# A change to a kernel

A Trainium2 kernel in Tile. Each change is traced through the code before it is run; then its result is given, and at the end why.

## The inputs

From the reference program:

~~~python
kernel_name = 'mk_seq_postln_d1_jaxref_r8_c759ae'
_drawn_inputs = setup_inputs
def setup_inputs(seed: int=0):
    np.random.seed(seed)
    _w = jnp.asarray
    def _L0_attn_setup():
        import jax, jax.numpy as jnp
        import numpy as np
        D_MODEL = 128
        N_HEADS = 16
        WINDOW = 32
        SEQ = 512
        BATCH = 1
        NEG_INF = -1e+30
        key = jax.random.key(seed)
        ks = jax.random.split(key, 5)
        scale = 0.02
        inp = {'x': jax.random.normal(ks[0], (BATCH, SEQ, D_MODEL), jnp.float32)}
        for i, name in enumerate(['Wq', 'Wk', 'Wv', 'Wo']):
            inp[name] = jax.random.normal(ks[1 + i], (D_MODEL, D_MODEL), jnp.float32) * scale
        for name in ['bq', 'bk', 'bv', 'bo']:
            inp[name] = jnp.zeros((D_MODEL,), jnp.float32)
        return inp
    _L0_attn_in = _L0_attn_setup()
    def _L0_ffn_setup():
        import jax, jax.numpy as jnp
        import numpy as np
        B, S, D, E, F, TOP_K = (4, 256, 128, 8, 512, 2)
        key = jax.random.key(seed)
        k0, k1, k2, k3 = jax.random.split(key, 4)
        init = lambda k, shape, fan: (jax.random.normal(k, shape, jnp.float32) / np.sqrt(fan)).astype(jnp.float32)
        return {'x': jax.random.normal(k0, (B, S, D), jnp.float32), 'gate_w': init(k1, (D, E), D), 'w1': init(k2, (E, D, F), D), 'b1': jnp.zeros((E, F), jnp.float32), 'w2': init(k3, (E, F, D), F), 'b2': jnp.zeros((E, D), jnp.float32)}
    _L0_ffn_in = _L0_ffn_setup()
    _d = {'L0_attn_x': _L0_attn_in['x'], 'L0_attn_Wq': _L0_attn_in['Wq'], 'L0_attn_bq': _L0_attn_in['bq'], 'L0_attn_Wk': _L0_attn_in['Wk'], 'L0_attn_bk': _L0_attn_in['bk'], 'L0_attn_Wv': _L0_attn_in['Wv'], 'L0_attn_bv': _L0_attn_in['bv'], 'L0_attn_Wo': _L0_attn_in['Wo'], 'L0_attn_bo': _L0_attn_in['bo'], 'L0_ffn_gate_w': _L0_ffn_in['gate_w'], 'L0_ffn_w1': _L0_ffn_in['w1'], 'L0_ffn_b1': _L0_ffn_in['b1'], 'L0_ffn_w2': _L0_ffn_in['w2'], 'L0_ffn_b2': _L0_ffn_in['b2']}
    _x0 = _d['L0_attn_x']
    _d['L0_attn_x'] = jax.random.normal(jax.random.fold_in(jax.random.key(seed), 1), (32, 256, 128), dtype=_x0.dtype)
    del _x0
    return _d
def setup_inputs(seed=0):
    import zlib
    import numpy as np
    out = dict(_drawn_inputs(seed))
    spreads = {'L0_attn_bq': (0.0, 0.8),
     'L0_attn_bk': (0.0, 0.8),
     'L0_attn_bv': (0.0, 0.1),
     'L0_attn_bo': (0.0, 0.1),
     'L0_ffn_b1': (0.0, 0.1),
     'L0_ffn_b2': (0.0, 0.1)}
    factors = {'L0_attn_Wq': 7.801, 'L0_attn_Wk': 7.443}
    for name, (base, spread) in spreads.items():
        noise = np.random.default_rng([zlib.crc32(name.encode()), seed]).standard_normal(out[name].shape)
        drawn = base * np.exp(spread * noise) if base else spread * noise
        out[name] = jnp.asarray(drawn.astype(out[name].dtype))
    for name, factor in factors.items():
        out[name] = (out[name] * factor).astype(out[name].dtype)
    return out
~~~

## The kernel

This version passes the check below. Parts that the changes do not touch are left out, as marked.

~~~python
import heapq
import math
from contextlib import ExitStack
import concourse.bass as bass
import concourse.tile as tile
from concourse import mybir
from concourse.bass import ts
from concourse.masks import make_identity
from concourse._compat import with_exitstack
F32 = mybir.dt.float32
BF16 = mybir.dt.bfloat16
I32 = mybir.dt.int32
SP = mybir.EngineType.SP
PE = mybir.EngineType.PE
ACT = mybir.EngineType.Activation
DVE = mybir.EngineType.DVE
POOL = mybir.EngineType.Pool
AFTER = mybir.DependencyInfo(mybir.DependencyClass.Sync, mybir.DependencyReason.DATA)
AF = mybir.ActivationFunctionType
ALU = mybir.AluOpType
AX = mybir.AxisListType
PSUM = bass.MemoryType.PSUM
P = 128
TB = 512
NT = TB // P
W = 32
NEG = -1.0e30
EPS = 1e-5
SEGMENTS = (12, 4)
RMAX = 21
UNIT = 8.14
DUE = dict(
# ... lines 33 to 35 left out
    gather=31.35,
# ... lines 37 to 40 left out
    select=2.37,
# ... lines 42 to 48 left out
SWITCH = -0.26
ROUNDS = (1, 2, 3, 4, 5, 6, 7, 8, 9, 10, 11, 12, 13, 14, 15, 16)
ROUND_DUE = 31.65
PACE = dict(
    PE=1.145,
    ACT=1.063,
    DVE=1.282,
    POOL=1.033,
    SP=0.803,
)
ROUND = 1.5 * 2.0**23
def bcast(ap, axis, n):
    ap = ap.unsqueeze(axis)
    shape = list(ap.shape)
    shape[axis] = n
    return ap.to_broadcast(shape)
class Plan:
    LATENCY = {PE: 0.3, ACT: 0.15, DVE: 0.06, POOL: 0.15, SP: 0.05}
    PACE = {PE: PACE["PE"], ACT: PACE["ACT"], DVE: PACE["DVE"], POOL: PACE["POOL"], SP: PACE["SP"]}
    def __init__(self, **units):
        self.free = dict(units)
        self.stages, self.by_key = [], {}
    def add(self, key, costs, run, needs=(), due=0.0, takes=(), gives=(), rest=(), table=None, wait=0.0):
        g = dict(
            key=key, costs=costs, run=run, needs=list(needs), due=due, takes=takes, gives=gives,
            rest=rest,
            table=table, wait=wait, n=len(self.stages), then=[],
        )
        self.stages.append(g)
        self.by_key[key] = g
    def order(self):
# ... lines 80 to 86 left out
        def later(t, what, x):
            nonlocal count
            count += 1
            heapq.heappush(coming, (t, count, what, x))
# ... lines 91 to 93 left out
        while coming:
# ... lines 95 to 112 left out
            for e in engines:
# ... lines 114 to 135 left out
                if g["rest"]:
                    later(now + cost, "rest", g)
                later(now + cost + self.LATENCY[e] + g["wait"], "end", g)
        stuck = {g["key"]: g["takes"] for r in ready.values() for g in r}
        assert len(out) == len(self.stages), (stuck, self.free)
# ... lines 141 to 160 left out
):
    nc = tc.nc
    B, S, D = x.shape
    E, _, F = w1.shape
    H = 16
    HD = D // H
    HG = P // W
    NG = H // HG
    NB = S // W
    NBLK = B * S // TB
    FC = F // P
    DE = D + E
    WC = F + FC * D + FC + D
    SCALE = 1.0 / math.sqrt(HD)
    xf = x.rearrange("b s d -> (b s) d").rearrange("(n j p) d -> n p j d", j=NT, p=P)
    of = out.rearrange("b s d -> (b s) d").rearrange("(n j p) d -> n p j d", j=NT, p=P)
    const = ctx.enter_context(tc.tile_pool(name="const", bufs=1))
    io = ctx.enter_context(tc.tile_pool(name="io", bufs=3))
    p1 = ctx.enter_context(tc.tile_pool(name="p1", bufs=1))
    p2 = ctx.enter_context(tc.tile_pool(name="p2", bufs=2))
    p3 = ctx.enter_context(tc.tile_pool(name="p3", bufs=3))
    small = ctx.enter_context(tc.tile_pool(name="small", bufs=3))
    keep = ctx.enter_context(tc.tile_pool(name="keep", bufs=1))
    wpool = ctx.enter_context(tc.tile_pool(name="wpool", bufs=6))
    dram = ctx.enter_context(tc.tile_pool(name="dram", bufs=1, space=bass.MemoryType.DRAM))
    ps_s = ctx.enter_context(tc.tile_pool(name="ps_s", bufs=1, space=PSUM))
    ps_m = ctx.enter_context(tc.tile_pool(name="ps_m", bufs=1, space=PSUM))
    ps_h = ctx.enter_context(tc.tile_pool(name="ps_h", bufs=2, space=PSUM))
    ps_y = ctx.enter_context(tc.tile_pool(name="ps_y", bufs=1, space=PSUM))
    segs = []
    for n in SEGMENTS:
        R = n * TB // P + 2
        nt = E * R + E
        segs.append(dict(
            first=sum(g["n"] for g in segs), n=n, R=R, nt=nt,
            xs=dram.tile([nt * P, D], F32, name=f"xs_{len(segs)}"),
            ys=dram.tile([nt * P, D], I32, name=f"ys_{len(segs)}"),
            scatters=[], reads=[], writes=[],
        ))
    seg_of = [g for g in segs for _ in range(g["n"])]
    assert len(seg_of) == NBLK
    xt = {}
    def load_x(i):
        xt[i] = io.tile([P, NT, D], F32, tag="x", name=f"x_{i}")
        nc.sync.dma_start(xt[i], xf[i])
    load_x(0)
    NR = E * FC + 4
    rows = const.tile([NR, P], F32, name="rows")
# ... lines 209 to 212 left out
    wq_sb = const.tile([P, D], F32, name="wq_sb")
    wk_sb = const.tile([P, D], F32, name="wk_sb")
    wv_sb = const.tile([P, D], F32, name="wv_sb")
    wog = const.tile([P, DE], F32, name="wog")
    gate_sb = const.tile([P, E], F32, name="gate_sb")
    for t, src in ((wq_sb, Wq), (wk_sb, Wk), (wv_sb, Wv), (wog[:, 0:D], Wo), (gate_sb, gate_w)):
        nc.sync.dma_start(t, src)
    wcat = dram.tile([E, P, WC], F32, name="wcat")
# ... lines 221 to 227 left out
    ident = const.tile([P, DE], F32, name="ident")
    make_identity(nc, ident[:, 0:P])
    idn = ident[:, 0:P]
    qm4 = const.tile([P, NG, HG], F32, name="qm4")
# ... lines 232 to 234 left out
        pattern=[[-W, NG], [-HD, HG]], channel_multiplier=1,
# ... lines 236 to 238 left out
        pattern=[[W, NG], [HD, HG]], channel_multiplier=-1,
    )
    qmask = const.tile([P, HG], F32, name="qmask")
    nc.vector.tensor_reduce(qmask, qm4.rearrange("p g h -> p h g"), AX.X, ALU.add)
    def ps(shape, name):
        return ps_m.tile(shape, F32, tag="m", name=name)
    bias_ps = ps([P, NR], "bias_ps")
    nc.tensor.transpose(bias_ps, rows, idn[:NR, :NR])
    biases = const.tile([P, NR], F32, name="biases")
    nc.vector.tensor_copy(biases, bias_ps)
    nc.scalar.dma_start(
        wcat[:, :, F + FC * D : F + FC * D + FC].rearrange("e p c -> p e c"),
        biases[:, 0 : E * FC].rearrange("p (e c) -> p e c", c=FC),
    )
    bq_c, bk_c, bv_c, bo_c = (biases[:, E * FC + n : E * FC + n + 1] for n in range(4))
    bqm = const.tile([P, HG], F32, name="bqm")
    nc.vector.tensor_scalar(bqm, qmask, bq_c, None, ALU.mult)
    am_f = const.tile([P, NB, 2 * W], F32, name="am_f")
    nc.gpsimd.memset(am_f, 0.0)
# ... lines 258 to 268 left out
    amask = const.tile([P, NB, 2 * W], BF16, name="amask")
    nc.vector.tensor_copy(amask, am_f)
    pick = const.tile([P, HG, W], BF16, name="pick")
    pick_f = const.tile([P, W], F32, name="pick_f")
# ... lines 273 to 276 left out
    ones_bd = const.tile([P, HG, HD], F32, name="ones_bd")
# ... lines 278 to 283 left out
    cen = const.tile([P, P], F32, name="cen")
# ... lines 285 to 291 left out
    woT = const.tile([P, P], F32, name="woT")
# ... lines 293 to 296 left out
    wvg = const.tile([P, DE], F32, name="wvg")
# ... lines 298 to 302 left out
    bb = const.tile([P, 2, P], F32, name="bb")
# ... lines 304 to 306 left out
    nc.tensor.matmul(b_ps, bb[:, 0, :], wog, start=True, stop=False)
    nc.tensor.matmul(b_ps, bb[:, 1, :], ident, start=False, stop=True)
    brow = const.tile([P, DE], F32, name="brow")
    nc.vector.tensor_copy(brow, b_ps)
    rev = const.tile([P, E], F32, name="rev")
    nc.gpsimd.iota(rev, pattern=[[-1, E]], base=E, channel_multiplier=0,
                   allow_small_or_imprecise_dtypes=True)
    cnt_f = const.tile([P, 2, P], F32, name="cnt_f")
    nc.gpsimd.memset(cnt_f, 1.0)
    nc.gpsimd.affine_select(
        out=cnt_f[:, 0, :], in_=cnt_f[:, 0, :], compare_op=ALU.is_gt, fill=0.0, base=0,
        pattern=[[1, P]], channel_multiplier=-1,
    )
    cnt_w = const.tile([P, 2, P], BF16, name="cnt_w")
    nc.vector.tensor_copy(cnt_w, cnt_f)
    tri = const.tile([1, E + 1, E + 1], F32, name="tri")
# ... lines 323 to 325 left out
        pattern=[[1, E + 1], [-1, E + 1]], channel_multiplier=0,
    )
    iota_r = const.tile([1, RMAX], F32, name="iota_r")
    nc.gpsimd.iota(iota_r, pattern=[[1, RMAX]], base=0, channel_multiplier=0,
                   allow_small_or_imprecise_dtypes=True)
    minus_half = const.tile([P, NT], F32, name="minus_half")
    nc.gpsimd.memset(minus_half, -0.5)
    zero_t = const.tile([P, D], F32, name="zero_t")
    nc.gpsimd.memset(zero_t, 0.0)
    v_bds = []
    for n in range(2):
        t = const.tile([P, TB // W, D], F32, name=f"v_bd_{n}")
        nc.gpsimd.memset(t, 0.0)
        v_bds.append(t)
    for g in segs:
        for e in range(E):
            r = (E * g["R"] + e) * P
            nc.sync.dma_start(g["xs"][r : r + P], zero_t)
        base = const.tile([P, E + 1], F32, name=f"base_{g['first']}")
        nc.gpsimd.iota(base, pattern=[[g["R"] * P, E + 1]], base=0, channel_multiplier=0,
                       allow_small_or_imprecise_dtypes=True)
        g["base"] = base
        done = const.tile([1, E + 1], F32, name=f"done_{g['first']}")
        nc.gpsimd.iota(done, pattern=[[g["R"] // 2, E + 1]], base=0, channel_multiplier=0,
                       allow_small_or_imprecise_dtypes=True)
        g["done"] = done
    bank = ps_y.tile([P, 2 * 2 * P], F32, name="bank")
    xT_bank = bank[:, 0 : 2 * P]
    y_bank = bank[:, 2 * P :].rearrange("p (n d) -> p n d", d=D)
    issued = {}
    def apart(engine, dma, others, reason):
        if issued.get(engine) in others:
            engine.nop()
        ins = issued[engine] = dma()
        for o in others:
            tc.declare_no_dep(ins.ins, o.ins, reason=reason)
        return ins
    def after(ins, others, reason):
        for o in others:
            tc.add_manual_dep(ins.ins, o.ins.name, AFTER, reason=reason)
    hush = [None]
    def copy(engine, out, in_):
        nc.scalar.copy(out, in_) if engine is ACT else nc.vector.tensor_copy(out, in_)
    st = [dict() for _ in range(NBLK)]
    def x_transposed(i):
        t = ps([P, TB], f"x_ps_{i}")
        for j in range(NT):
            nc.tensor.transpose(t[:, ts(j, P)], xt[i][:, j, :], idn)
        st[i]["x_ps"] = t
    def x_copied(i, engine):
        st[i]["xT"] = p1.tile([P, TB], F32, tag="xT", name=f"xT_{i}")
        copy(engine, st[i]["xT"], st[i]["x_ps"])
    def project(i):
        d = st[i]
        t = ps_s.tile([P, NG, TB], F32, tag="s", name=f"qkv_ps_{i}")
        nc.tensor.matmul(t[:, 0, :], wq_sb, d["xT"], start=True, stop=True)
        nc.tensor.matmul(t[:, 1, :], wk_sb, d["xT"], start=True, stop=True)
        for j in range(NT):
            nc.tensor.matmul(
                t[:, 2 + j // 2, (j % 2) * DE : (j % 2 + 1) * DE], d["xT"][:, ts(j, P)], wvg,
                start=True, stop=True,
            )
        d["qkv"] = t
    def q_spread(i, h, engine):
        d = st[i]
        if "q_bd" not in d:
            d["q_bd"] = p1.tile([P, TB // W, HG, W], F32, tag="q_bd", name=f"q_bd_{i}")
        out = d["q_bd"][:, :, h, :]
        in_ = d["qkv"][:, 0, :].rearrange("p (n q) -> p n q", q=W)
        bias, scale = bqm[:, h : h + 1], qmask[:, h : h + 1]
        if engine is ACT:
            nc.scalar.activation(out, in_, AF.Identity, bias=bias, scale=scale)
        else:
            nc.vector.tensor_scalar(out, in_, scale, bias, ALU.mult, ALU.add)
    def k_biased(i, engine):
        kT = st[i]["kT"] = p1.tile([P, TB], F32, tag="kT", name=f"kT_{i}")
        in_ = st[i]["qkv"][:, 1, :]
        if engine is ACT:
            nc.scalar.activation(kT, in_, AF.Identity, bias=bk_c)
        else:
            nc.vector.tensor_scalar(kT, in_, bk_c, None, ALU.add)
    def v_copied(i, engine):
        vx = st[i]["vx"] = p1.tile([P, NT, DE], F32, tag="vx", name=f"vx_{i}")
        copy(
            engine, vx.rearrange("p (a b) c -> p a b c", b=2),
            st[i]["qkv"][:, 2:4, 0 : 2 * DE].rearrange("p a (b c) -> p a b c", c=DE),
        )
    def v_out(i):
        vd = st[i]["vd"] = dram.tile([TB, D], F32, name=f"vd_{i}")
        nc.sync.dma_start(vd.rearrange("(j p) c -> p j c", p=P), st[i]["vx"][:, :, 0:D])
    def v_in(i, h):
        nc.sync.dma_start(
            v_bds[i % 2][h * W : (h + 1) * W, :, h * W : (h + 1) * W],
            st[i]["vd"][:, h * W : (h + 1) * W].rearrange("(n k) c -> k n c", k=W),
        )
    def x_bias(i):
        vx = st[i]["vx"]
        xb = p2.tile([P, NT, DE], F32, tag="xb", name=f"xb_{i}")
        nc.gpsimd.tensor_tensor(xb[:, :, 0:D], xt[i], bcast(brow[:, 0:D], 1, NT), ALU.add)
        nc.gpsimd.tensor_tensor(
            xb[:, :, D:DE], vx[:, :, D:DE], bcast(brow[:, D:DE], 1, NT), ALU.add
        )
        st[i]["xb"] = xb
    def scores(i, u):
        d = st[i]
        t = ps_s.tile([P, NG, NB, 2 * W], F32, tag="s", name=f"s_ps_{i}_{u}")
# ... lines 432 to 450 left out
        d["s", u] = p1.tile([P, NG, NB, 2 * W], F32, tag="s", name=f"s_{i}_{u}")
    def greatest(i, u, half):
        d = st[i]
        d["mx", u, half] = small.tile([P, 2 * NB], F32, tag="mx", name=f"mx_{i}_{u}_{half}")
        src = d["s_ps", u][:, 2 * half : 2 * half + 2].rearrange("p g n k -> p (g n) k")
        nc.vector.tensor_reduce(d["mx", u, half], src, AX.X, ALU.max)
    def less_max(i, u, half):
        d = st[i]
        gs = slice(2 * half, 2 * half + 2)
        nc.vector.tensor_tensor(
            d["s", u][:, gs].rearrange("p g n k -> p (g n) k"),
            d["s_ps", u][:, gs].rearrange("p g n k -> p (g n) k"),
            bcast(d["mx", u, half], 2, 2 * W), ALU.subtract,
        )
    def exps(i, u, half):
        s = st[i]["s", u][:, 2 * half : 2 * half + 2].rearrange("p g n k -> p (g n k)")
        nc.scalar.activation(s, s, AF.Exp, scale=SCALE)
    def transposed(i, u, half):
        gs = slice(2 * half, 2 * half + 2)
        if half == 0:
            st[i]["pT", u] = p1.tile([P, NG, NB * 2 * W], F32, tag="pT", name=f"pT_{i}_{u}")
        nc.vector.transpose(
            st[i]["pT", u][:, gs].rearrange("p g k -> p (g k)"),
            st[i]["s", u][:, gs].rearrange("p g n k -> p (g n k)"),
        )
# ... lines 476 to 496 left out
    def inverse(i, u):
        r = p2.tile([P, S], F32, tag="r", name=f"r_{i}_{u}")
        nc.scalar.activation(r, st[i]["a", u][:, 1, :], AF.Ln)
        nc.scalar.activation(r, r, AF.Exp, scale=-1.0)
        st[i]["r", u] = r
    def scaled(i, u):
        aT = p1.tile([P, S], F32, tag="aT", name=f"aT_{i}_{u}")
        nc.vector.tensor_tensor(aT, st[i]["a", u][:, 0, :], st[i]["r", u], ALU.mult)
        st[i]["aT", u] = aT
    def output(i, u):
        d = st[i]
        t = ps([P, 2, DE], f"o_ps_{i}_{u}")
        for j in range(2):
            nc.tensor.matmul(t[:, j, :], d["aT", u][:, ts(j, P)], wog, start=True, stop=True)
        d["o", u] = t
    def residual(i, u):
        d = st[i]
        xr = p2.tile([P, 2, DE], F32, tag="xr", name=f"xr_{i}_{u}")
        nc.vector.tensor_tensor(xr, d["o", u], d["xb"][:, 2 * u : 2 * u + 2], ALU.add)
        d["xr", u] = xr
    def measured(i, u):
        st[i]["mv", u] = moments(st[i]["xr", u], 2, f"a{i}_{u}")
    def moments(src, n, name):
        bn = small.tile([P, n, 6], F32, tag="bn", name=f"bn_{name}")
        mv = small.tile([P, n, 2], F32, tag="mv", name=f"mv_{name}")
        for j in range(n):
            nc.vector.bn_stats(bn[:, j, :], src[:, j, 0:D])
            nc.vector.bn_aggr(mv[:, j, :], bn[:, j, :])
        return mv
    def root(mv, n, name):
        rstd = small.tile([P, n], F32, tag="rstd", name=f"rstd_{name}")
        nc.gpsimd.tensor_scalar(rstd, mv[:, :, 1], EPS, None, ALU.add)
        nc.gpsimd.tensor_tensor(rstd, rstd, minus_half[:, 0:n], ALU.pow)
        return rstd
    def rooted(i, u):
        st[i]["rstd", u] = root(st[i]["mv", u], 2, f"a{i}_{u}")
    def normed(i, u):
        d = st[i]
        if u == 0:
            d["x1"] = keep.tile([P, NT, D], F32, name=f"x1_{i}")
            d["lg"] = small.tile([P, NT, E], F32, tag="lg", name=f"lg_{i}")
        js = slice(2 * u, 2 * u + 2)
        xr, mv, rstd = d["xr", u], d["mv", u], d["rstd", u]
        nmr = small.tile([P, 2], F32, tag="nmr", name=f"nmr_{i}_{u}")
        nc.vector.scalar_tensor_tensor(nmr, mv[:, :, 0], -1.0, rstd, ALU.mult, ALU.mult)
        nc.vector.tensor_tensor(d["lg"][:, js, :], xr[:, :, D:DE], bcast(rstd, 2, E), ALU.mult)
        d["nmr", u] = nmr
    def applied(i, u, engine):
        d = st[i]
        xr, mv, rstd, nmr = (d[k, u] for k in ("xr", "mv", "rstd", "nmr"))
        for j in range(2):
            out, in_ = d["x1"][:, 2 * u + j, :], xr[:, j, 0:D]
            if engine is ACT:
                nc.scalar.activation(
                    out, in_, AF.Identity, bias=nmr[:, j : j + 1], scale=rstd[:, j : j + 1]
                )
            else:
                nc.vector.tensor_scalar(
                    out, in_, mv[:, j, 0:1], rstd[:, j : j + 1], ALU.subtract, ALU.mult
                )
    def tiny(i, shape, tag, dtype=F32):
        return small.tile(shape, dtype, tag=tag, name=f"{tag}_{i}")
    def choose(i):
        d = st[i]
        full = [P, NT, E]
        lg = d["lg"]
        kk = tiny(i, [P, 2, NT, E], "kk")
        def first_of_greatest(vals, n):
            m = tiny(i, [P, NT], f"m{n}")
            nc.vector.tensor_reduce(m, vals, AX.X, ALU.max)
            k = kk[:, n - 1]
            nc.vector.tensor_tensor(k, vals, bcast(m, 2, E), ALU.is_equal)
            nc.vector.tensor_tensor(k, k, bcast(rev, 1, NT), ALU.mult)
            r = tiny(i, [P, NT], f"r{n}")
            nc.vector.tensor_reduce(r, k, AX.X, ALU.max)
            nc.vector.tensor_tensor(k, k, bcast(r, 2, E), ALU.is_equal)
            return m, k
        m1, k1 = first_of_greatest(lg, 1)
        lg2 = tiny(i, full, "lg2")
        nc.vector.scalar_tensor_tensor(lg2, k1, NEG, lg, ALU.mult, ALU.add)
        m2, k2 = first_of_greatest(lg2, 2)
        mb = tiny(i, full, "mb", BF16)
        nc.vector.tensor_tensor(mb, k1, k2, ALU.add)
        gap = tiny(i, [P, NT], "gap")
        nc.vector.tensor_tensor(gap, m1, m2, ALU.subtract)
        d.update(kk=kk, mb=mb, gap=gap)
    def ranks(i):
        mb = st[i]["mb"]
        r_ps = ps([P, NT + 1, E], f"r_ps_{i}")
        nc.tensor.matmul(
            r_ps[:, 0:NT, :], cnt_w[:, 0, :], mb, start=True, stop=False, skip_group_check=True
        )
        for j in range(NT):
            nc.tensor.matmul(
                r_ps[:, j + 1 : NT + 1, :], cnt_w[:, 1, :], bcast(mb[:, j, :], 1, NT - j),
                start=False, stop=(j == NT - 1), skip_group_check=True,
            )
        st[i]["r_ps"] = r_ps
    def place(i):
        d, g = st[i], seg_of[i]
        r_ps, kk, base = d["r_ps"], d["kk"], g["base"]
        pos = tiny(i, [P, NT, E], "pos")
        nc.vector.tensor_tensor(pos, r_ps[:, 0:NT, :], bcast(base[:, 0:E], 1, NT), ALU.add)
        nbase = const.tile([P, E + 1], F32, name=f"base_{i}_next")
        nc.vector.tensor_tensor(nbase[:, 0:E], base[:, 0:E], r_ps[:, NT, :], ALU.add)
        nc.vector.tensor_copy(nbase[:, E : E + 1], base[:, E : E + 1])
        g["base"] = nbase
        nc.vector.tensor_tensor(kk, kk, bcast(pos, 1, 2), ALU.mult)
        rows = keep.tile([P, 2, NT], I32, name=f"rows_{i}")
        with nc.allow_low_precision(reason="whole numbers below 2**24"):
            nc.vector.tensor_reduce(rows, kk, AX.X, ALU.add)
        d["rows"] = rows
    def scatter(i, j, n):
        d, g = st[i], seg_of[i]
        ins = apart(
            nc.gpsimd,
            lambda: nc.gpsimd.indirect_dma_start(
                g["xs"], bass.IndirectOffsetOnAxis(ap=d["rows"][:, n, j : j + 1], axis=0),
                d["x1"][:, j, :], None,
            ),
# ... lines 617 to 621 left out
    def share(i):
        d = st[i]
        th = tiny(i, [P, NT], "th")
        nc.scalar.activation(th, d["gap"], AF.Tanh, scale=0.5)
        d["th"] = th
    def shared(i):
        th = st[i]["th"]
        c = keep.tile([P, NT, 2], F32, name=f"c_{i}")
        nc.vector.tensor_scalar(c[:, :, 0], th, 0.5, 0.5, ALU.mult, ALU.add)
        nc.vector.tensor_scalar(c[:, :, 1], th, -0.5, 0.5, ALU.mult, ALU.add)
        st[i]["c"] = c
    def certain(n):
        return max(0, (n * 2 * TB - E * (2 * P - 1) + 2 * P - 1) // (2 * P))
    def select(i, last):
        d, g = st[i], seg_of[i]
        rows = P if last else 2 * P
# ... lines 638 to 659 left out
        G = tiny(i, [1, RMAX, E], "G")[:, 0:m, :]
# ... lines 661 to 673 left out
        if last:
            tail = tiny(i, [1, E], "tail", I32)
            nc.vector.tensor_copy(tail, g["base"][0:1, 0:E])
            for e in range(E):
                r = nc.values_load(
                    tail[0:1, e : e + 1], engines=[SP], min_val=0, max_val=(g["nt"] - 1) * P,
                    skip_runtime_bounds_check_because="counts of a segment's tokens bound it",
                )
                ins = apart(
                    nc.sync, lambda: nc.sync.dma_start(g["xs"][bass.ds(r, P), :], zero_t),
                    g["scatters"] + g["reads"], "rows after all tokens of the expert",
                )
                g["scatters"] = g["scatters"] + [ins]
            d["scattered"] = g["scatters"]
        else:
# ... lines 689 to 692 left out
            nd = const.tile(row, F32, name=f"done_{i}_next")
            nc.vector.tensor_tensor(nd, dn, g["done"], ALU.add)
            g["done"] = nd
    def fetch(p, n):
        i, g, sel = p["i"], seg_of[p["i"]], st[p["i"]]["sel"][p["k"] == 1]
        r, k = p["rs"][n], p["k"]
        if n == 0:
            p["xg"] = p3.tile([P, 2, D], F32, tag="xg", name=f"xg_{p['name']}")
        e = nc.values_load(
            sel[0:1, 0, r : r + 1], engines=[SP], min_val=0, max_val=E - 1,
            skip_runtime_bounds_check_because="at most seven comparisons are summed",
        )
        w = wpool.tile([P, WC], F32, tag="w", name=f"w_{p['name']}_{n}")
# ... lines 706 to 714 left out
        ins = apart(
            nc.sync,
            lambda: nc.sync.dma_start(
                p["xg"][:, n * k : (n + 1) * k, :], src.rearrange("o p k d -> (o p) k d")
            ),
            [o for o in g["scatters"] if o not in known], "later tokens",
# ... lines 721 to 723 left out
    def rows_transposed(p):
        t = xT_bank
        for n in range(p["nt"]):
            nc.tensor.transpose(t[:, ts(n, P)], p["xg"][:, n, :], idn)
    def rows_copied(p, engine):
        p["xT"] = p3.tile([P, 2 * P], F32, tag="xTm", name=f"xTm_{p['name']}")
        copy(engine, p["xT"][:, 0 : p["nt"] * P], xT_bank[:, 0 : p["nt"] * P])
    def up(p, half):
        h_ps = ps_h.tile([P, 2, 2 * P], F32, tag="h", name=f"h_ps_{p['name']}_{half}")
# ... lines 733 to 736 left out
                nc.tensor.matmul(h_ps[:, c, :], p["ws"][0][:, f], p["xT"], start=True, stop=True)
# ... lines 738 to 743 left out
    def gelu(p, half):
        if half == 0:
            p["h"] = p2.tile([P, FC, 2 * P], F32, tag="h", name=f"h_{p['name']}")
        for c in range(2):
            b = F + FC * D + 2 * half + c
            if p["k"] == 2:
                parts = [(slice(0, 2 * P), p["ws"][0])]
            else:
                parts = [(slice(n * P, (n + 1) * P), p["ws"][n]) for n in range(p["nt"])]
# ... lines 753 to 757 left out
    def down(p):
        y_ps = y_bank
        for n in range(p["nt"]):
            for c in range(FC):
                nc.tensor.matmul(
                    y_ps[:, n, :], p["h"][:, c, ts(n, P)],
                    p["ws"][n][:, F + c * D : F + (c + 1) * D],
                    start=(c == 0), stop=(c == FC - 1),
                )
        p["y_ps"] = y_ps
    def finish_pair(p):
        g = seg_of[p["i"]]
        y = p2.tile([P, 2, D], F32, tag="y", name=f"y_{p['name']}")
        if p["k"] == 2:
            nc.vector.tensor_tensor(
                y, p["y_ps"], bcast(p["ws"][0][:, WC - D : WC], 1, 2), ALU.add
            )
        else:
            for n in range(p["nt"]):
                nc.vector.tensor_tensor(
                    y[:, n, :], p["y_ps"][:, n, :], p["ws"][n][:, WC - D : WC], ALU.add
                )
        p["y"] = y
    def stored(p, n):
        g, k = seg_of[p["i"]], p["k"]
        dst = g["ys"].rearrange("(t k p) d -> t p k d", k=k, p=P)[bass.ds(p["ids"][n], 1)]
        ins = apart(
            nc.sync,
            lambda: nc.sync.dma_start(
                dst.rearrange("o p k d -> (o p) k d"),
                p["y"][:, n * k : (n + 1) * k, :].bitcast(I32),
            ),
            g["writes"], "tiles of their own",
        )
        g["writes"].append(ins)
    def gather(i, j, n):
        d, g = st[i], seg_of[i]
        if (j, n) == (0, 0):
            d["yg"] = p2.tile([P, NT, 2, D], F32, tag="yg", name=f"yg_{i}")
        ins = nc.gpsimd.indirect_dma_start(
            d["yg"][:, j, n, :].bitcast(I32), None, g["ys"],
            bass.IndirectOffsetOnAxis(ap=d["rows"][:, n, j : j + 1], axis=0),
        )
        issued[nc.gpsimd] = ins
        after(ins, g["writes"] + hush, "rows of all tiles; not during small matmuls")
    def weigh(i, engine):
        d = st[i]
        flat = d["yg"].rearrange("p j n d -> p (j n) d")
        eng = nc.gpsimd if engine is POOL else nc.vector
        eng.tensor_tensor(flat, flat, bcast(d["c"].rearrange("p j n -> p (j n)"), 2, D), ALU.mult)
    def summed(i, engine):
        d = st[i]
        acc = d["acc"] = p2.tile([P, NT, D], F32, tag="acc", name=f"acc_{i}")
        eng = nc.gpsimd if engine is POOL else nc.vector
        eng.tensor_tensor(acc, d["yg"][:, :, 0, :], d["yg"][:, :, 1, :], ALU.add)
    def last_moments(i):
        d = st[i]
        nc.vector.tensor_tensor(d["acc"], d["acc"], d["x1"], ALU.add)
        d["mvf"] = moments(d["acc"], NT, f"f{i}")
    def last_root(i):
        st[i]["rstdf"] = root(st[i]["mvf"], NT, f"f{i}")
    def last_bias(i):
        d = st[i]
        nmr = d["nmrf"] = small.tile([P, NT], F32, tag="nmrf", name=f"nmrf_{i}")
        nc.vector.scalar_tensor_tensor(
            nmr, d["mvf"][:, :, 0], -1.0, d["rstdf"], ALU.mult, ALU.mult
        )
    def conclude(i, j, engine):
        d = st[i]
        if "out" not in d:
            d["out"] = io.tile([P, NT, D], F32, tag="o", name=f"o_{i}", bufs=2)
# ... lines 829 to 837 left out
    def put_out(i):
        nc.sync.dma_start(of[i], st[i]["out"])
    plan = Plan(
        s=1, m=1, h=2, xT_bank=1, y_bank=1,
        quiet=1,
        x=2, xT=1, q_bd=1, kT=1, vx=1, v_bd=2, xb=2, sc=1, pT=1, r=2, aT=1, xr=2,
        w=6, xg=3, xTm=3, hs=2, y=2, yg=2, acc=2, o=2,
    )
    add = plan.add
    for i in range(NBLK):
        t = 2 * UNIT * i
        g = seg_of[i]
        if i:
            add(("load_x", i), {SP: 0.39}, lambda i=i: load_x(i), due=t - 60, takes=("x",), wait=2.5)
        tp = t + DUE["project"]
        add(("x_transposed", i), {PE: 0.66}, lambda i=i: x_transposed(i),
# ... lines 854 to 869 left out
        add(("spread", i), {SP: 0.0}, None, parts, tp, (), ("s",))
        add(("v_out", i), {SP: 0.38}, lambda i=i: v_out(i), [("v", i)], tp, wait=2.2)
        for h in range(HG):
            add(("v_in", i, h), {SP: 0.48}, lambda i=i, h=h: v_in(i, h), [("v_out", i)], tp,
                ("v_bd",) if h == 0 else (), wait=2.2)
            if h:
                plan.by_key["v_in", i, h]["needs"].append(("v_in", i, 0))
        add(("x_bias", i), {POOL: 1.5}, lambda i=i: x_bias(i), [("v", i)], tp + 4, ("xb",), ("vx", "x"))
        plan.by_key["x_bias", i]["needs"].append(("v_out", i))
        for u in range(2):
# ... lines 880 to 908 left out
            add(("applied", *k), {ACT: 0.6, DVE: 0.7}, lambda e, k=k: applied(*k, e),
                [("normed", *k)], tw, (), ("xr",))
        td = tw + DUE["choose"]
        add(("choose", i), {DVE: 2.3}, lambda i=i: choose(i), [("normed", i, 0), ("normed", i, 1)], td)
        add(("ranks", i), {PE: 0.2}, lambda i=i: ranks(i), [("choose", i)], td, ("m",))
        add(("place", i), {DVE: 1.0}, lambda i=i: place(i),
            [("ranks", i)] + [("place", i - 1)] * (i > 0), td, (), ("m",))
        add(("share", i), {ACT: 0.2}, lambda i=i: share(i), [("choose", i)], td + 10, table="gelu")
        add(("shared", i), {DVE: 0.32}, lambda i=i: shared(i), [("share", i)], td + 10)
        for j in range(NT):
            for n in range(2):
                add(("scatter", i, j, n), {POOL: 1.26}, lambda i=i, j=j, n=n: scatter(i, j, n),
                    [("place", i), ("applied", i, j // 2)], td + DUE["scatter"],
                    ("quiet",), rest=("quiet",), wait=1.8)
    pairs, taken = [], {}
    for i in range(NBLK):
# ... lines 925 to 929 left out
        rest = 2 * TB // P * n + E - 1 - 2 * certain(n) if end else 0
        assert max(m, rest) <= RMAX
        st[i].update(m={False: m, True: rest}, sel={})
# ... lines 933 to 943 left out
        for n, (rs, k) in enumerate(rounds):
# ... lines 945 to 947 left out
    before = None
    for p in pairs:
        i, k, nt, name = p["i"], p["k"], p["nt"], p["name"]
        due = p["due"] + DUE["pair"]
        prev = lambda what: [(what, before["name"])] if before else []
# ... lines 953 to 957 left out
        fetched = []
        for n in range(len(p["rs"])):
            first = [("fetch", before["name"], len(before["rs"]) - 1)] if before and n == 0 else fetched[-1:]
            add(("fetch", name, n), {SP: 1.35}, lambda p=p, n=n: fetch(p, n),
                [("select", i, k == 1)] + scattered + first, due + DUE["fetch"],
                ("w", "xg") if n == 0 else ("w",), wait=3.5)
            fetched.append(("fetch", name, n))
        add(("rows_transposed", name), {PE: 0.33 * full}, lambda p=p: rows_transposed(p),
            fetched + prev("rows_transposed"), due, ("xT_bank",), ("xg",))
        add(("rows_copied", name), {ACT: 0.37, DVE: 0.42}, lambda e, p=p: rows_copied(p, e),
            [("rows_transposed", name)], due, ("xTm",), ("xT_bank",))
        for half in range(2):
            last = [("up", name, 0)] if half else [(("up", before["name"], 1))] if before else []
# ... lines 971 to 976 left out
        dd = due + DUE["down"]
        add(("down", name), {PE: 1.8 * full}, lambda p=p: down(p),
            [("gelu", name, 0), ("gelu", name, 1)] + prev("down"), dd, ("y_bank",), ("hs",))
        add(("finish", name), {DVE: 0.42 if k == 2 else 0.57 * full}, lambda p=p: finish_pair(p),
            [("down", name)], dd, ("y",), ("y_bank",) + ("w",) * len(p["rs"]))
        for n in range(len(p["rs"])):
            add(("stored", name, n), {SP: 0.36}, lambda p=p, n=n: stored(p, n),
                [("finish", name)], dd, (), ("y",) if n + 1 == len(p["rs"]) else (), wait=2.2)
            if n:
                plan.by_key["stored", name, n]["needs"].append(("stored", name, n - 1))
        before = p
    for i in range(NBLK):
        g = seg_of[i]
        wrote = [
            ("stored", p["name"], n) for p in pairs if seg_of[p["i"]] is g for n in range(len(p["rs"]))
        ]
        t = 2 * UNIT * (g["first"] + g["n"] + i - g["first"]) + DUE["gather"]
        for n in range(2 * NT):
            add(("gather", i, n), {POOL: 1.26}, lambda i=i, n=n: gather(i, n // 2, n % 2),
                wrote + [("gather", i, 0)] * (n > 0) + [("gather", i - 1, 7)] * (i > 0 and n == 0),
                t, ("yg", "quiet") if n == 0 else ("quiet",), rest=("quiet",), wait=1.8)
        tf = t + DUE["final"]
        add(("weigh", i), {POOL: 1.9, DVE: 1.25}, lambda e, i=i: weigh(i, e),
            [("gather", i, n) for n in range(2 * NT)] + [("shared", i)], tf)
        add(("summed", i), {POOL: 1.27, DVE: 0.68}, lambda e, i=i: summed(i, e), [("weigh", i)], tf,
            ("acc",), ("yg",))
        add(("last_moments", i), {DVE: 2.5}, lambda i=i: last_moments(i), [("summed", i)], tf)
        add(("last_root", i), {POOL: 1.31}, lambda i=i: last_root(i), [("last_moments", i)], tf)
# ... lines 1005 to 1010 left out
        add(("put_out", i), {SP: 0.39}, lambda i=i: put_out(i), [("conclude", i, j) for j in range(NT)],
            tf, (), ("o", "acc"), wait=2.2)
    table = None
    with tc.manual_schedule():
# ... lines 1015 to 1021 left out
_INS = [
# ... lines 1023 to 1026 left out
def kernel(**inputs):
# ... lines 1028 to 1034 left out
    for name in _INS:
# ... lines 1036 to 1038 left out
        args.append(nc.dram_tensor(f"in_{name}_dram", a.shape, dt, kind="ExternalInput").ap())
    shape = tuple(inputs["L0_attn_x"].shape)
    args.append(nc.dram_tensor("out_0_dram", shape, _mybir.dt.float32, kind="ExternalOutput").ap())
# ... lines 1042 to 1046 left out
~~~

## The check

Each version is built for the chip and then run in the instruction-level simulator with its race detector on. The run must end, and the outputs must be finite and agree with the reference within bounds. A version can fail by a data race, a semaphore race, a deadlock, NaN or inf, wrong values, a read of memory that it has not written, or a refusal by the build. The simulator fills memory that was never written with NaN and refuses most reads of bytes that still belong to an earlier tile. Tile gives a tile its slot at its first write; tiles of one tag take their slots in the order in which the code first writes them, while other ready work may be reordered; a deadlock over slots is found when the kernel is built.

## Change 1, to the kernel above

~~~diff
--- before.py
+++ after.py
@@ -38,6 +38,7 @@
     project=-21.43,
     x=-14.85,
     final=20.0,
+    back=0.0,
     select=2.37,
     choose=1.49,
     then=4.12,
@@ -170,7 +171,9 @@
     NBLK = B * S // TB
     FC = F // P
     DE = D + E
-    WC = F + FC * D + FC + D
+    DR = D + 2
+    WB = F + FC * D
+    WC = WB + FC + 1 + D
     SCALE = 1.0 / math.sqrt(HD)
     xf = x.rearrange("b s d -> (b s) d").rearrange("(n j p) d -> n p j d", j=NT, p=P)
     of = out.rearrange("b s d -> (b s) d").rearrange("(n j p) d -> n p j d", j=NT, p=P)
@@ -193,8 +196,8 @@
         nt = E * R + E
         segs.append(dict(
             first=sum(g["n"] for g in segs), n=n, R=R, nt=nt,
-            xs=dram.tile([nt * P, D], F32, name=f"xs_{len(segs)}"),
-            ys=dram.tile([nt * P, D], I32, name=f"ys_{len(segs)}"),
+            xs=dram.tile([nt * P, DR], F32, name=f"xs_{len(segs)}"),
+            ys=dram.tile([2 * n * TB + 2 * P, D], F32, name=f"ys_{len(segs)}"),
             scatters=[], reads=[], writes=[],
         ))
     seg_of = [g for g in segs for _ in range(g["n"])]
@@ -246,10 +249,15 @@
     nc.tensor.transpose(bias_ps, rows, idn[:NR, :NR])
     biases = const.tile([P, NR], F32, name="biases")
     nc.vector.tensor_copy(biases, bias_ps)
-    nc.scalar.dma_start(
-        wcat[:, :, F + FC * D : F + FC * D + FC].rearrange("e p c -> p e c"),
-        biases[:, 0 : E * FC].rearrange("p (e c) -> p e c", c=FC),
+    rev = const.tile([P, E], F32, name="rev")
+    nc.gpsimd.iota(rev, pattern=[[-1, E]], base=E, channel_multiplier=0,
+                   allow_small_or_imprecise_dtypes=True)
+    b1r = const.tile([P, E, FC + 1], F32, name="b1r")
+    nc.vector.tensor_copy(
+        b1r[:, :, 0:FC], biases[:, 0 : E * FC].rearrange("p (e c) -> p e c", c=FC)
     )
+    nc.vector.tensor_copy(b1r[:, :, FC], rev)
+    nc.scalar.dma_start(wcat[:, :, WB : WB + FC + 1].rearrange("e p c -> p e c"), b1r)
     bq_c, bk_c, bv_c, bo_c = (biases[:, E * FC + n : E * FC + n + 1] for n in range(4))
     bqm = const.tile([P, HG], F32, name="bqm")
     nc.vector.tensor_scalar(bqm, qmask, bq_c, None, ALU.mult)
@@ -308,9 +316,6 @@
     nc.tensor.matmul(b_ps, bb[:, 1, :], ident, start=False, stop=True)
     brow = const.tile([P, DE], F32, name="brow")
     nc.vector.tensor_copy(brow, b_ps)
-    rev = const.tile([P, E], F32, name="rev")
-    nc.gpsimd.iota(rev, pattern=[[-1, E]], base=E, channel_multiplier=0,
-                   allow_small_or_imprecise_dtypes=True)
     cnt_f = const.tile([P, 2, P], F32, name="cnt_f")
     nc.gpsimd.memset(cnt_f, 1.0)
     nc.gpsimd.affine_select(
@@ -330,8 +335,12 @@
                    allow_small_or_imprecise_dtypes=True)
     minus_half = const.tile([P, NT], F32, name="minus_half")
     nc.gpsimd.memset(minus_half, -0.5)
-    zero_t = const.tile([P, D], F32, name="zero_t")
-    nc.gpsimd.memset(zero_t, 0.0)
+    blank = {}
+    for n in sorted(set(SEGMENTS)):
+        t = blank[n] = const.tile([P, DR], F32, name=f"blank_{n}")
+        nc.gpsimd.memset(t, 0.0)
+        nc.gpsimd.iota(t[:, D : D + 1], pattern=[[0, 1]], base=2 * n * TB, channel_multiplier=2,
+                       allow_small_or_imprecise_dtypes=True)
     v_bds = []
     for n in range(2):
         t = const.tile([P, TB // W, D], F32, name=f"v_bd_{n}")
@@ -340,7 +349,7 @@
     for g in segs:
         for e in range(E):
             r = (E * g["R"] + e) * P
-            nc.sync.dma_start(g["xs"][r : r + P], zero_t)
+            nc.sync.dma_start(g["xs"][r : r + P], blank[g["n"]])
         base = const.tile([P, E + 1], F32, name=f"base_{g['first']}")
         nc.gpsimd.iota(base, pattern=[[g["R"] * P, E + 1]], base=0, channel_multiplier=0,
                        allow_small_or_imprecise_dtypes=True)
@@ -530,10 +539,16 @@
         return rstd
     def rooted(i, u):
         st[i]["rstd", u] = root(st[i]["mv", u], 2, f"a{i}_{u}")
+    def numbered(i):
+        d, g = st[i], seg_of[i]
+        d["x1"] = keep.tile([P, NT, DR], F32, name=f"x1_{i}")
+        nc.gpsimd.iota(
+            d["x1"][:, :, D], pattern=[[2 * P, NT]], base=2 * TB * (i - g["first"]),
+            channel_multiplier=2, allow_small_or_imprecise_dtypes=True,
+        )
     def normed(i, u):
         d = st[i]
         if u == 0:
-            d["x1"] = keep.tile([P, NT, D], F32, name=f"x1_{i}")
             d["lg"] = small.tile([P, NT, E], F32, tag="lg", name=f"lg_{i}")
         js = slice(2 * u, 2 * u + 2)
         xr, mv, rstd = d["xr", u], d["mv", u], d["rstd", u]
@@ -545,7 +560,7 @@
         d = st[i]
         xr, mv, rstd, nmr = (d[k, u] for k in ("xr", "mv", "rstd", "nmr"))
         for j in range(2):
-            out, in_ = d["x1"][:, 2 * u + j, :], xr[:, j, 0:D]
+            out, in_ = d["x1"][:, 2 * u + j, 0:D], xr[:, j, 0:D]
             if engine is ACT:
                 nc.scalar.activation(
                     out, in_, AF.Identity, bias=nmr[:, j : j + 1], scale=rstd[:, j : j + 1]
@@ -567,7 +582,7 @@
             k = kk[:, n - 1]
             nc.vector.tensor_tensor(k, vals, bcast(m, 2, E), ALU.is_equal)
             nc.vector.tensor_tensor(k, k, bcast(rev, 1, NT), ALU.mult)
-            r = tiny(i, [P, NT], f"r{n}")
+            r = d["x1"][:, :, D + 1] if n == 1 else tiny(i, [P, NT], f"r{n}")
             nc.vector.tensor_reduce(r, k, AX.X, ALU.max)
             nc.vector.tensor_tensor(k, k, bcast(r, 2, E), ALU.is_equal)
             return m, k
@@ -680,7 +695,7 @@
                     skip_runtime_bounds_check_because="counts of a segment's tokens bound it",
                 )
                 ins = apart(
-                    nc.sync, lambda: nc.sync.dma_start(g["xs"][bass.ds(r, P), :], zero_t),
+                    nc.sync, lambda: nc.sync.dma_start(g["xs"][bass.ds(r, P), :], blank[g["n"]]),
                     g["scatters"] + g["reads"], "rows after all tokens of the expert",
                 )
                 g["scatters"] = g["scatters"] + [ins]
@@ -697,7 +712,7 @@
         i, g, sel = p["i"], seg_of[p["i"]], st[p["i"]]["sel"][p["k"] == 1]
         r, k = p["rs"][n], p["k"]
         if n == 0:
-            p["xg"] = p3.tile([P, 2, D], F32, tag="xg", name=f"xg_{p['name']}")
+            p["xg"] = p3.tile([P, 2, DR], F32, tag="xg", name=f"xg_{p['name']}", bufs=4)
         e = nc.values_load(
             sel[0:1, 0, r : r + 1], engines=[SP], min_val=0, max_val=E - 1,
             skip_runtime_bounds_check_because="at most seven comparisons are summed",
@@ -724,7 +739,7 @@
     def rows_transposed(p):
         t = xT_bank
         for n in range(p["nt"]):
-            nc.tensor.transpose(t[:, ts(n, P)], p["xg"][:, n, :], idn)
+            nc.tensor.transpose(t[:, ts(n, P)], p["xg"][:, n, 0:D], idn)
     def rows_copied(p, engine):
         p["xT"] = p3.tile([P, 2 * P], F32, tag="xTm", name=f"xTm_{p['name']}")
         copy(engine, p["xT"][:, 0 : p["nt"] * P], xT_bank[:, 0 : p["nt"] * P])
@@ -745,7 +760,7 @@
         if half == 0:
             p["h"] = p2.tile([P, FC, 2 * P], F32, tag="h", name=f"h_{p['name']}")
         for c in range(2):
-            b = F + FC * D + 2 * half + c
+            b = WB + 2 * half + c
             if p["k"] == 2:
                 parts = [(slice(0, 2 * P), p["ws"][0])]
             else:
@@ -767,7 +782,7 @@
         p["y_ps"] = y_ps
     def finish_pair(p):
         g = seg_of[p["i"]]
-        y = p2.tile([P, 2, D], F32, tag="y", name=f"y_{p['name']}")
+        y = p3.tile([P, 2, D], F32, tag="y", name=f"y_{p['name']}")
         if p["k"] == 2:
             nc.vector.tensor_tensor(
                 y, p["y_ps"], bcast(p["ws"][0][:, WC - D : WC], 1, 2), ALU.add
@@ -778,28 +793,37 @@
                     y[:, n, :], p["y_ps"][:, n, :], p["ws"][n][:, WC - D : WC], ALU.add
                 )
         p["y"] = y
-    def stored(p, n):
-        g, k = seg_of[p["i"]], p["k"]
-        dst = g["ys"].rearrange("(t k p) d -> t p k d", k=k, p=P)[bass.ds(p["ids"][n], 1)]
+    def numbers(p):
+        p["to"] = p3.tile([P, 2], I32, tag="to", name=f"to_{p['name']}", bufs=6)
+        n = 0
+        for w in p["ws"][:: p["k"]]:
+            ns = slice(n, n + p["k"])
+            nc.vector.scalar_tensor_tensor(
+                p["to"][:, ns], p["xg"][:, ns, D + 1], w[:, WB + FC : WB + FC + 1],
+                p["xg"][:, ns, D], ALU.not_equal, ALU.add,
+            )
+            n += p["k"]
+    def returned(p, n):
+        g = seg_of[p["i"]]
         ins = apart(
-            nc.sync,
-            lambda: nc.sync.dma_start(
-                dst.rearrange("o p k d -> (o p) k d"),
-                p["y"][:, n * k : (n + 1) * k, :].bitcast(I32),
+            nc.gpsimd,
+            lambda: nc.gpsimd.indirect_dma_start(
+                g["ys"], bass.IndirectOffsetOnAxis(ap=p["to"][:, n : n + 1], axis=0),
+                p["y"][:, n, :], None, bounds_check=2 * g["n"] * TB - 1, oob_is_err=False,
             ),
-            g["writes"], "tiles of their own",
-        )
+            g["writes"], "rows of their own",
+        )
+        after(ins, hush, "not during small matmuls")
         g["writes"].append(ins)
-    def gather(i, j, n):
+    def collect(i):
         d, g = st[i], seg_of[i]
-        if (j, n) == (0, 0):
-            d["yg"] = p2.tile([P, NT, 2, D], F32, tag="yg", name=f"yg_{i}")
-        ins = nc.gpsimd.indirect_dma_start(
-            d["yg"][:, j, n, :].bitcast(I32), None, g["ys"],
-            bass.IndirectOffsetOnAxis(ap=d["rows"][:, n, j : j + 1], axis=0),
-        )
-        issued[nc.gpsimd] = ins
-        after(ins, g["writes"] + hush, "rows of all tiles; not during small matmuls")
+        d["yg"] = p2.tile([P, NT, 2, D], F32, tag="yg", name=f"yg_{i}")
+        r = 2 * TB * (i - g["first"])
+        ins = nc.sync.dma_start(
+            d["yg"].rearrange("p j n d -> p j (n d)"),
+            g["ys"][r : r + 2 * TB].rearrange("(j p n) d -> p j (n d)", p=P, n=2),
+        )
+        after(ins, g["writes"], "results of all tiles")
     def weigh(i, engine):
         d = st[i]
         flat = d["yg"].rearrange("p j n d -> p (j n) d")
@@ -812,7 +836,7 @@
         eng.tensor_tensor(acc, d["yg"][:, :, 0, :], d["yg"][:, :, 1, :], ALU.add)
     def last_moments(i):
         d = st[i]
-        nc.vector.tensor_tensor(d["acc"], d["acc"], d["x1"], ALU.add)
+        nc.vector.tensor_tensor(d["acc"], d["acc"], d["x1"][:, :, 0:D], ALU.add)
         d["mvf"] = moments(d["acc"], NT, f"f{i}")
     def last_root(i):
         st[i]["rstdf"] = root(st[i]["mvf"], NT, f"f{i}")
@@ -841,7 +865,7 @@
         s=1, m=1, h=2, xT_bank=1, y_bank=1,
         quiet=1,
         x=2, xT=1, q_bd=1, kT=1, vx=1, v_bd=2, xb=2, sc=1, pT=1, r=2, aT=1, xr=2,
-        w=6, xg=3, xTm=3, hs=2, y=2, yg=2, acc=2, o=2,
+        w=6, xg=4, xTm=3, hs=2, y=3, to=6, yg=2, acc=2, o=2,
     )
     add = plan.add
     for i in range(NBLK):
@@ -909,6 +933,8 @@
             add(("applied", *k), {ACT: 0.6, DVE: 0.7}, lambda e, k=k: applied(*k, e),
                 [("normed", *k)], tw, (), ("xr",))
         td = tw + DUE["choose"]
+        add(("numbered", i), {POOL: 0.3}, lambda i=i: numbered(i), [("residual", i, 0)], tw)
+        plan.by_key["normed", i, 0]["needs"].append(("numbered", i))
         add(("choose", i), {DVE: 2.3}, lambda i=i: choose(i), [("normed", i, 0), ("normed", i, 1)], td)
         add(("ranks", i), {PE: 0.2}, lambda i=i: ranks(i), [("choose", i)], td, ("m",))
         add(("place", i), {DVE: 1.0}, lambda i=i: place(i),
@@ -963,7 +989,7 @@
                 ("w", "xg") if n == 0 else ("w",), wait=3.5)
             fetched.append(("fetch", name, n))
         add(("rows_transposed", name), {PE: 0.33 * full}, lambda p=p: rows_transposed(p),
-            fetched + prev("rows_transposed"), due, ("xT_bank",), ("xg",))
+            fetched + prev("rows_transposed"), due, ("xT_bank",))
         add(("rows_copied", name), {ACT: 0.37, DVE: 0.42}, lambda e, p=p: rows_copied(p, e),
             [("rows_transposed", name)], due, ("xTm",), ("xT_bank",))
         for half in range(2):
@@ -979,25 +1005,24 @@
             [("gelu", name, 0), ("gelu", name, 1)] + prev("down"), dd, ("y_bank",), ("hs",))
         add(("finish", name), {DVE: 0.42 if k == 2 else 0.57 * full}, lambda p=p: finish_pair(p),
             [("down", name)], dd, ("y",), ("y_bank",) + ("w",) * len(p["rs"]))
-        for n in range(len(p["rs"])):
-            add(("stored", name, n), {SP: 0.36}, lambda p=p, n=n: stored(p, n),
-                [("finish", name)], dd, (), ("y",) if n + 1 == len(p["rs"]) else (), wait=2.2)
-            if n:
-                plan.by_key["stored", name, n]["needs"].append(("stored", name, n - 1))
+        add(("numbers", name), {DVE: 0.17 * len(p["rs"])}, lambda p=p: numbers(p),
+            [("rows_transposed", name)], dd, ("to",), ("xg",))
+        for n in range(nt):
+            add(("returned", name, n), {POOL: 1.26}, lambda p=p, n=n: returned(p, n),
+                [("finish", name), ("numbers", name)] + [("returned", name, 0)] * n,
+                dd + DUE["back"], ("quiet",), ("y", "to") if n + 1 == nt else (), rest=("quiet",),
+                wait=1.8)
         before = p
     for i in range(NBLK):
         g = seg_of[i]
         wrote = [
-            ("stored", p["name"], n) for p in pairs if seg_of[p["i"]] is g for n in range(len(p["rs"]))
+            ("returned", p["name"], n) for p in pairs if seg_of[p["i"]] is g for n in range(p["nt"])
         ]
         t = 2 * UNIT * (g["first"] + g["n"] + i - g["first"]) + DUE["gather"]
-        for n in range(2 * NT):
-            add(("gather", i, n), {POOL: 1.26}, lambda i=i, n=n: gather(i, n // 2, n % 2),
-                wrote + [("gather", i, 0)] * (n > 0) + [("gather", i - 1, 7)] * (i > 0 and n == 0),
-                t, ("yg", "quiet") if n == 0 else ("quiet",), rest=("quiet",), wait=1.8)
+        add(("collect", i), {SP: 0.39}, lambda i=i: collect(i), wrote, t, ("yg",), wait=3.0)
         tf = t + DUE["final"]
         add(("weigh", i), {POOL: 1.9, DVE: 1.25}, lambda e, i=i: weigh(i, e),
-            [("gather", i, n) for n in range(2 * NT)] + [("shared", i)], tf)
+            [("collect", i), ("shared", i)], tf)
         add(("summed", i), {POOL: 1.27, DVE: 0.68}, lambda e, i=i: summed(i, e), [("weigh", i)], tf,
             ("acc",), ("yg",))
         add(("last_moments", i), {DVE: 2.5}, lambda i=i: last_moments(i), [("summed", i)], tf)
~~~

### Trace

1. Hunks in order.
- `DUE` gains `back`.
- `DR = 130`, `WB = 1024`, `WC = 1024 + 4 + 1 + 128 = 1157`.
- `xs` rows widen to 130; `ys` becomes F32 with `2*n*TB + 256` rows.
- `rev` moves up; `b1r` [P, 8, 5] goes to `wcat[:, :, 1024:1029]`.
- `zero_t` becomes `blank[n]`, column 128 = `2*n*TB + 2p`; both padding DMAs use it.
- `numbered` allocates `x1` [P, 4, 130] and writes column 128; `applied` writes 0:128; `choose` writes column 129.
- Tag `xg`: width 130, 4 slots; transposes read 0:128; `gelu` uses `WB`.
- Tag `y` moves to `p3`; `numbers` (tag `to`, I32, 6 slots), `returned` and `collect` replace `stored` and `gather`.
- Plan: `xg=4, y=3, to=6`; the `xg` give moves to `numbers`; new stages.

2. `wcat` layout. `gelu` reads b = 1024..1027, the b1 columns. `numbers` reads column 1028, which holds `rev[e] = 8 - e`. `finish_pair` reads `WC - D : WC` = 1029:1157. The DMAs that fill the rest (lines 221 to 227) are left out. `rev` is now defined before `b1r` reads it, and `choose` still finds the name.

3. Who writes all 130 columns of `x1` before `scatter` reads `d["x1"][:, j, :]`? Column 128 comes from `numbered`, which `("normed", i, 0)` needs. `choose` needs both `normed` stages, so `d["x1"]` exists when it writes column 129. `scatter` needs `place` (after `choose`) and `applied`. Does `applied(i, 1)` find `d["x1"]`? It needs only `("normed", i, 1)`, and the needs of that stage lie in lines 880 to 908, left out. All three parts are traced before the scatter.

4. Row numbers. Token (i, j, p) carries `1024*(i - first) + 256j + 2p`; `numbers` adds 1 where column 129 differs from column 1028 of the tile's weights. Column 129 is the maximum of `k * rev`, the `rev` of the first choice. Block 0, j=0, p=0 gives rows 0 and 1. Block 11, j=3, p=127 gives 11264 + 768 + 254 = 12286 and 12287, and `bounds_check` = 2·12·512 − 1 = 12287. Segment two, i=15: base 3072, top row 4095, bound 4095. `collect` reads `(j p n)` = 256j + 2p + n from `r = 1024*(i - first)`, and n=0 meets `c[:, :, 0]`, the first-choice weight. The two sides agree.

5. Padding rows. A blank row has column 129 = 0, never a `rev` value, so its index is `2*n*TB + 2p + 1`, 12289 to 12543 in segment one. These exceed the bound and lie inside the 12544 rows of `ys`, so they miss the rows `collect` reads whether dropped or written. Could a fetched row be neither token nor blank? The source tiles come from `select` and `fetch`, left out.

6. `numbers` loops over `p["ws"][:: p["k"]]`. With k=2 and one weight tile: one trip, `ns = 0:2`. With k=1, nt=2: trips 0:1 and 1:2. With nt=1: 0:1, and `returned` reads only n=0. Operands are SBUF on VectorE, all from partition 0, and the scalar is [P, 1]. The output is I32 and `op1` is `ALU.add` on values below 2^24. `place` wraps its I32 `tensor_reduce` in `allow_low_precision`; whether an elementwise add needs that, the Trainium skill does not say. This stays an open risk at the build.

7. Which units protect the tiles that `numbers` reads? It reads `xg` and gives `("xg",)`, which fits the four slots. It also reads `w`, but `w` is given by another stage: `("y_bank",) + ("w",) * len(p["rs"])` in `finish`. `finish` needs only `("down", name)`, and `numbers` needs only `("rows_transposed", name)`. Neither needs the other, and both have due `dd`, so the plan may return a `w` unit before `numbers` is traced.

8. Can that order occur? `numbers` takes `to` and becomes ready long before `finish`, which sits behind `up`, `gelu` and `down`. It is held when all six `to` units are out, or when VectorE stages with earlier dues come first. `to` returns only at the last `returned` of a pair, a 1.26 stage on POOL. That stage takes the single `quiet` unit, shared with eight `scatter` stages per block. A backlog is bounded by `y=3`: at most three pairs have finished and await `returned`. A pair between `numbers` and `finish` holds `w`. For `finish(p)` to run, at most two earlier pairs hold `y`, and `down` runs in order (`prev("down")`, `y_bank=1`), so at most two earlier pairs hold `to`.

9. The other four `to` units could go only to later pairs whose `numbers` overtook pair p. Those later pairs need `xg`: p holds one of four until its `numbers`, so three later pairs are fetched at a time, and each frees its `xg` on its own `numbers`. But `rows_transposed` runs in order and p was ready first with a due no later, so p takes `to` first under a due ordering. Exhaustion of `to` therefore does not delay `numbers(p)` past `finish(p)`. The remaining delay is VectorE priority: `numbers` and `finish` share `dd`, and `finish` was added first. If attention stages with earlier dues keep VectorE busy until `down` ends, `finish` may precede `numbers`. The selection lies in `order`, left out.

10. What follows from that order? `finish(p)` gives `w`, and a `fetch` is traced that writes a seventh tile of tag `w` in `wpool` (`bufs=6`). Its slot is free only after `numbers(p)` reads column 1028. That fetch waits on SP. `numbers(p)` on VectorE depends on `xg(p)`, `w(p)` and a `to` slot, all earlier. A cycle needs a VectorE instruction traced between the two that depends on the new fetch or on SP work queued behind it; the `wait=3.5` after a fetch leaves room for the 0.17 stage. A stall is possible, a cycle is unlikely. With n=0 the fetch also takes `xg`.

11. DRAM ordering. `returned` declares no dependency among `g["writes"]`, whose in-bound rows are distinct by step 4. `collect` has `after(ins, g["writes"], ...)` and needs all `wrote`. The Trainium skill, DMA: Bandwidth & Descriptors, warns that indices repeated within one scatter keep one writer; each token appears once per tile and padding indices differ by p. The same padding row recurs across DMAs, and `bounds_check` with `oob_is_err=False` is the line meant to drop it. `after(ins, hush, ...)` replaces the edge `gather` had. `("returned", name, 0)] * n` orders n=1 last, so it gives `y` and `to` correctly; `y=3` matches `p3`.

12. Space. `p3` gains one `xg` slot and three `y` slots, about 4 KiB, `p2` loses 2 KiB, `x1` grows by 16 × 32 bytes, constants by about 1 KiB. The total cannot be formed.

13. Weighing. Indices, layouts and first writes agree, and no fault is certain. Open risks, in order of meeting: a build refusal of the I32 add or of space, a slot cycle over `w`, and a race report on repeated padding rows. The riskiest new access is the scatter in `returned`, closed by `bounds_check=2 * g["n"] * TB - 1` and by `after(ins, g["writes"], ...)` in `collect`. The forecast is a pass.

Verdict before the run: it passes the check (chance of passing: 60 in 100).

### Result

The version passed the check.

## Why change 1 passed

A near version deadlocked:

~~~text
DeadlockException: Deadlock detected!
Tile to_2_2_3_1974 (needed by I-1975, InstTensorScalarPtr from kernel.py::801) is waiting for a slot of tag 'to' of pool 'p3' (bufs=3); all of that tag's slots are held by to_2_2_0_1899, to_2_2_1_1970, to_2_2_2_1972.
If the tiles on a line above must be live at the same time, raise bufs= for their tag or give some of them another tag.
  line 1067, in kernel: with _tile.TileContext(nc) as tc:
~~~

From that version to this one:

~~~diff
--- before.py
+++ after.py
@@ -795,5 +795,5 @@
         p["y"] = y
     def numbers(p):
-        p["to"] = p3.tile([P, 2], I32, tag="to", name=f"to_{p['name']}")
+        p["to"] = p3.tile([P, 2], I32, tag="to", name=f"to_{p['name']}", bufs=6)
         n = 0
         for w in p["ws"][:: p["k"]]:
@@ -866,5 +866,5 @@
         quiet=1,
         x=2, xT=1, q_bd=1, kT=1, vx=1, v_bd=2, xb=2, sc=1, pT=1, r=2, aT=1, xr=2,
-        w=6, xg=4, xTm=3, hs=2, y=3, yg=2, acc=2, o=2,
+        w=6, xg=4, xTm=3, hs=2, y=3, to=6, yg=2, acc=2, o=2,
     )
     add = plan.add
@@ -1007,9 +1007,9 @@
             [("down", name)], dd, ("y",), ("y_bank",) + ("w",) * len(p["rs"]))
         add(("numbers", name), {DVE: 0.17 * len(p["rs"])}, lambda p=p: numbers(p),
-            [("rows_transposed", name)], dd, (), ("xg",))
+            [("rows_transposed", name)], dd, ("to",), ("xg",))
         for n in range(nt):
             add(("returned", name, n), {POOL: 1.26}, lambda p=p, n=n: returned(p, n),
                 [("finish", name), ("numbers", name)] + [("returned", name, 0)] * n,
-                dd + DUE["back"], ("quiet",), ("y",) if n + 1 == nt else (), rest=("quiet",),
+                dd + DUE["back"], ("quiet",), ("y", "to") if n + 1 == nt else (), rest=("quiet",),
                 wait=1.8)
         before = p
~~~

The place most exposed was the new tag `to`. It is written by `numbers` on VectorE and read by the scatter in `returned` on GpSimd. `numbers` needs only `("rows_transposed", name)`, so it can run several pairs ahead, while the reader must wait for `finish` and for the single `quiet` unit.

The rule comes from the check and the message. A tile gets its slot at its first write and keeps it until its readers are done. A write that finds no free slot waits, and it deadlocks if the release of the slots needs work queued behind it. A plan that traces no more live tiles of a tag than the tag has slots avoids that deadlock.

In the near version `to` had the pool default `bufs=3` and no plan unit. `to_2_2_3_1974`, needed by `I-1975` (the `scalar_tensor_tensor` of `numbers`), found all three slots held by `to_2_2_0_1899`, `to_2_2_1_1970` and `to_2_2_2_1972`. Their release likely needed VectorE work queued behind `I-1975`, such as `finish`; the message does not name it.

This version closes the gap with lines that agree. The tile has `bufs=6` and the plan has `to=6`. `numbers` takes `("to",)`, and the last `returned` gives `("y", "to")`. A seventh `numbers` is traced only after the readers of an earlier tile. The message shows four tiles wanted at once, which fits in six. `bufs=6` alone, or a unit of three, was not run.

The trace in hindsight. Steps 8 and 9 touched the deciding tag: six `to` units, returned at the last `returned`. They did not state that matching `to=6` to `bufs=6` prevents the slot deadlock, and step 13 named the scatter as the riskiest access.

Steps 2, 3, 5, 6 and 9 rested on left-out code: the `wcat` fill, the needs of `normed`, `select`, `fetch` and `order`.

The result settles that the build accepts the I32 add and the space, that no cycle forms over `w` in this schedule, and that the simulator reports no race on padding rows. `numbers` still reads `w` with no plan edge to `finish`. The chip was not run.

To carry over. When a change adds a tile tag to a kernel whose plan fixes the trace order, and the writer can run ahead of a reader on another engine, check that the plan traces no more live tiles of the tag than its `bufs`, for example by a plan unit equal to its `bufs`. The unit is taken at the first write and given after the last read.
